# A change to a kernel

A Trainium2 kernel in Tile for eight cores. Each change is traced through the code before it is run; then its result is given, and at the end why.

## The inputs

From the reference program:

~~~python
kernel_name = 'mk_cond_resid_d1_seqx_r2_6301cc'
_drawn_inputs = setup_float32
def setup_float32(seed: int=0):
    np.random.seed(seed)
    _w = jnp.asarray
    def _rec_inputs():
        import jax
        import jax.numpy as jnp
        _rk = jax.random.key(0)
        x = -0.0002928 + 1 * jax.random.normal(jax.random.fold_in(_rk, 1), (8, 512, 512), jnp.float32)
        _lenS = 512 - jax.random.randint(jax.random.fold_in(_rk, 7), (8,), 0, max(1, 512 // 4) + 1, jnp.int32)
        _lenS2 = 512 - jax.random.randint(jax.random.fold_in(_rk, 8), (8,), 0, max(1, 512 // 4) + 1, jnp.int32)
        cond_1024 = 0.0061147 + 1.02565 * jax.random.normal(jax.random.fold_in(_rk, 11), (8, 512), jnp.float32)
        return (x, cond_1024)
    x, cond_1024 = _rec_inputs()
    def _L0_cond_setup():
        import jax, jax.numpy as jnp
        import numpy as np
        D_MODEL = 512
        NUM_HEADS = 16
        HEAD_DIM = D_MODEL // NUM_HEADS
        def _split_heads(t):
            B, S, _ = t.shape
            return t.reshape(B, S, NUM_HEADS, HEAD_DIM).transpose(0, 2, 1, 3)
        key = jax.random.key(0)
        ks = jax.random.split(key, 8)
        B, S = (4, 512)
        scale = 1.0 / np.sqrt(D_MODEL)
        return {'x': jax.random.normal(ks[0], (B, S, D_MODEL), jnp.float32), 'tokens': jax.random.normal(ks[1], (B, 1, D_MODEL), jnp.float32), 'Wq': jax.random.normal(ks[2], (D_MODEL, D_MODEL), jnp.float32) * scale, 'bq': jnp.zeros((D_MODEL,), jnp.float32), 'Wk': jax.random.normal(ks[3], (D_MODEL, D_MODEL), jnp.float32) * scale, 'bk': jnp.zeros((D_MODEL,), jnp.float32), 'Wv': jax.random.normal(ks[4], (D_MODEL, D_MODEL), jnp.float32) * scale, 'bv': jnp.zeros((D_MODEL,), jnp.float32)}
    _L0_cond_all = _L0_cond_setup()
    _L0_cond_in = {k: v for k, v in _L0_cond_all.items() if k in ('Wq', 'bq', 'Wk', 'bk', 'Wv', 'bv')}
    del _L0_cond_all
    return {'x': x, 'cond_1024': cond_1024, 'L0_cond_Wq': _L0_cond_in['Wq'], 'L0_cond_bq': _L0_cond_in['bq'], 'L0_cond_Wk': _L0_cond_in['Wk'], 'L0_cond_bk': _L0_cond_in['bk'], 'L0_cond_Wv': _L0_cond_in['Wv'], 'L0_cond_bv': _L0_cond_in['bv']}
def setup_float32(seed=0):
    import zlib
    import numpy as np
    out = dict(_drawn_inputs(seed))
    spreads = {'L0_cond_bq': (0.0, 0.38), 'L0_cond_bk': (0.0, 0.8), 'L0_cond_bv': (0.0, 0.1)}
    factors = {}
    for name, (base, spread) in spreads.items():
        noise = np.random.default_rng([zlib.crc32(name.encode()), seed]).standard_normal(out[name].shape)
        drawn = base * np.exp(spread * noise) if base else spread * noise
        out[name] = jnp.asarray(drawn.astype(out[name].dtype))
    for name, factor in factors.items():
        out[name] = (out[name] * factor).astype(out[name].dtype)
    return out
def setup_inputs():
    return {k: jnp.asarray(v).astype(jnp.bfloat16) for k, v in setup_float32(0).items()}
~~~

## The kernel

This version passes the check below.

~~~python
import math
import concourse.bass as bass
from concourse import mybir
from concourse.libnrt import (
    PhysicalAddress,
    get_dma_mask_from_physical,
    logical_to_physical_core_id,
)
from concourse.masks import make_identity
BF = mybir.dt.bfloat16
F32 = mybir.dt.float32
ACT = mybir.ActivationFunctionType
ALU = mybir.AluOpType
ENG = mybir.EngineType
R = 8
S = 512
D = 512
H = 16
HD = 32
P = 128
NT = S // P
NG = 4
ARMS = 128
C2 = 2 * P
def input_shard_spec():
    return {}
def _peer(arm, rank):
    lg = arm.logical - arm.logical % 8 + rank
    phys = logical_to_physical_core_id(lg, node_id_4=arm.node_id_4, trn_type="TRN2")
    return PhysicalAddress.from_phys(phys, node_id=arm.node_id_4)
def _mask(arm, src, dst):
    return get_dma_mask_from_physical(_peer(arm, src).phys, _peer(arm, dst).phys)
def kernel(tc, ins, outs):
    nc = tc.nc
    x, cond = ins["x"], ins["cond_1024"]
    wq, wk, wv = ins["L0_cond_Wq"], ins["L0_cond_Wk"], ins["L0_cond_Wv"]
    bq, bv = ins["L0_cond_bq"], ins["L0_cond_bv"]
    ov = outs[0][:, :, :].rearrange("r (t p) d -> p t r d", p=P)
    scale = 1.0 / math.sqrt(HD)
    with (
        tc.sbuf_pool(name="const", bufs=1) as const,
        tc.sbuf_pool(name="work", bufs=3) as work,
        tc.sbuf_pool(name="probs", bufs=20) as probs,
        tc.psum_pool(name="ps_s", bufs=3) as ps_s,
        tc.psum_pool(name="ps_m", bufs=2) as ps_m,
    ):
        recv_a = [const.tile([P, R, 2, C2], BF, name=f"recv_a{k}") for k in range(2)]
        recv_b = [const.tile([P, R, C2], BF, name=f"recv_b{k}") for k in range(NT)]
        xT = [const.tile([P, NT, S // 2], BF, name=f"xT{k}") for k in range(2)]
        w0T = [const.tile([P, NT, P], BF, name=f"w0T{k}") for k in range(2)]
        wqT = const.tile([P, NT, D - P], BF, name="wqT")
        wkT = const.tile([P, NT, D - P], BF, name="wkT")
        wvT = const.tile([P, NT, D], BF, name="wvT")
        w0 = const.tile([P, 2, D], BF, name="w0")
        xs = const.tile([P, NT, D], BF, name="xs")
        bvb = const.tile([P, D], BF, name="bvb")
        xb = const.tile([P, NT, D], F32, name="xb")
        tT = const.tile([P, NT], BF, name="tT")
        bqT = const.tile([P, NT], BF, name="bqT")
        vsb = [const.tile([P, NT, H // 2, HD + 1], BF, name=f"vsb{c}") for c in range(2)]
        ident = const.tile([P, P], BF, name="ident")
        junk = const.tile([P, S], BF, name="junk")
        dummy = const.tile([P, 1], F32, name="dummy")
        def piece_a(q):
            return recv_a[q // 2][:, 0, q % 2]
        h = S // 2
        with tc.manual_schedule(engines={ENG.SP, ENG.Pool}):
            nc.sync.dma_start(w0[:, 1], wk[0:P, :])
            nc.gpsimd.dma_start(w0[:, 0], wq[0:P, :])
            for arm in tc.SwitchCoreId([ENG.SP, ENG.Pool], n=ARMS):
                me = arm.logical % R
                nc.sync.dma_start_transpose(xT[0][:], x[me, 0:h])
                nc.sync.dma_start_transpose(xT[1][:], x[me, h:])
                nc.gpsimd.dma_start(
                    tT[:], cond[me].rearrange("(t p) -> p t", p=P), allow_slow_non_contiguous=True
                )
            nc.gpsimd.dma_start(bqT[:], bq[:].rearrange("(t p) -> p t", p=P), allow_slow_non_contiguous=True)
            nc.sync.dma_start_transpose(wkT[:], wk[P:D, :])
            nc.sync.dma_start_transpose(wqT[:], wq[P:D, :])
            nc.sync.dma_start_transpose(wvT[:], wv[:, :])
            for arm in tc.SwitchCoreId([ENG.SP], n=ARMS):
                nc.sync.dma_start(xs[:], x[arm.logical % R].rearrange("(t p) d -> p t d", p=P))
            nc.sync.dma_start(bvb[:], bv[:].partition_broadcast(P))
        nc.vector.memset(junk[:], 0.0)
        nc.vector.memset(dummy[:], 0.0)
        make_identity(nc, ident[:])
        nc.scalar.activation(dummy[:], dummy[:], ACT.Exp)
        for c in range(2):
            nc.gpsimd.memset(vsb[c][:, :, :, HD : HD + 1], 1.0)
        for t in range(NT):
            nc.gpsimd.tensor_tensor(xb[:, t], xs[:, t], bvb[:], op=ALU.add)
        qT = [[const.tile([P, h], BF, name=f"qT{g}_{k}") for k in range(2)] for g in range(NG)]
        kT = [[const.tile([P, h], BF, name=f"kT{g}_{k}") for k in range(2)] for g in range(NG)]
        pts = {}
        def w_cols(n, g):
            if g == 0:
                return w0T[n]
            return (wqT, wkT)[n][:, :, (g - 1) * P : g * P]
        def proj(n, g, k):
            w = w_cols(n, g)
            ps = ps_m.tile([P, h], F32, name="ps", tag="m")
            for kt in range(NT):
                nc.tensor.matmul(ps[:], w[:, kt], xT[k][:, kt], start=kt == 0, stop=kt == NT - 1)
            if n:
                if g == 0 and k == 0:
                    nc.scalar.copy(kT[g][k][:], ps[:])
                else:
                    nc.vector.tensor_copy(kT[g][k][:], ps[:])
            else:
                nc.vector.tensor_scalar(qT[g][k][:], ps[:], qb[:, g : g + 1], None, op0=ALU.add)
        def proj_k(g):
            for k in range(2):
                proj(1, g, k)
        def proj_q(g):
            for k in range(2):
                proj(0, g, k)
        def bias_q(g0, g1):
            if g0 == 0:
                pb = ps_s.tile([P, 2, NT, P], F32, name="s")[:, 0, 0]
            else:
                pb = ps_m.tile([P, NG], F32, name="pb", tag="m")
            for g in range(g0, g1):
                w = w_cols(0, g)
                for kt in range(NT):
                    nc.tensor.matmul(pb[:, g : g + 1], w[:, kt], tT[:, kt : kt + 1], start=kt == 0, stop=kt == NT - 1)
            nc.vector.scalar_tensor_tensor(
                qb[:, g0:g1], bqT[:, g0:g1], 2.0, pb[:, g0:g1], op0=ALU.mult, op1=ALU.add
            )
        def proj_v(t, c):
            cs = slice(c * C2, (c + 1) * C2)
            ts = slice((t % 2) * P, (t % 2 + 1) * P)
            pv = ps_m.tile([P, C2], F32, name="pv", tag="m")
            for kt in range(NT):
                nc.tensor.matmul(pv[:], xT[t // 2][:, kt, ts], wvT[:, kt, cs], start=kt == 0, stop=kt == NT - 1)
            nc.vector.tensor_copy(vsb[c][:, t, :, 0:HD], pv[:].rearrange("p (h d) -> p h d", d=HD))
        def score_mms(i, s, kts):
            g, q = divmod(i, NT)
            for kt in kts:
                for hh in range(4):
                    r = slice(hh * HD, (hh + 1) * HD)
                    nc.tensor.matmul(
                        s[hh // 2][:, hh % 2, kt],
                        kT[g][kt // 2][r, (kt % 2) * P : (kt % 2 + 1) * P],
                        qT[g][q // 2][r, (q % 2) * P : (q % 2 + 1) * P],
                        start=True,
                        stop=True,
                        skip_group_check=True,
                    )
        def score_tiles(i):
            pts[i] = [probs.tile([P, 2, NT, P], BF, name="pt") for _ in range(2)]
            return [ps_s.tile([P, 2, NT, P], F32, name="s") for _ in range(2)]
        def scores(i):
            s = score_tiles(i)
            score_mms(i, s, range(NT))
            for j in range(2):
                nc.scalar.activation(pts[i][j][:], s[j][:], ACT.Exp, scale=scale)
        def weigh(i):
            g, q = divmod(i, NT)
            acc = ps_m.tile([P, 4, HD + 1], F32, name="acc", tag="m")
            for hh in range(4):
                for kt in range(NT):
                    nc.tensor.matmul(
                        acc[:, hh],
                        pts[i][hh // 2][:, hh % 2, kt],
                        vsb[g // 2][:, kt, 4 * (g % 2) + hh],
                        start=kt == 0,
                        stop=kt == NT - 1,
                        skip_group_check=True,
                    )
            rec = work.tile([P, 4, 1], F32, name="rec")
            nc.vector.reciprocal(rec[:], acc[:, :, HD : HD + 1])
            tmp = work.tile([P, 4, HD], F32, name="tmp")
            nc.vector.tensor_tensor(tmp[:], acc[:, :, 0:HD], rec[:].broadcast_to([P, 4, HD]), op=ALU.mult)
            dst = piece_a(q) if g < 2 else recv_b[q][:, 0]
            nc.vector.tensor_tensor(
                dst[:, (g % 2) * P : (g % 2 + 1) * P],
                tmp[:].rearrange("p h d -> p (h d)"),
                xb[:, q, g * P : (g + 1) * P],
                op=ALU.add,
            )
        qb = const.tile([P, NG], F32, name="qb")
        with tc.collective(replica_groups=[list(range(R))], shared_outs=[t[:] for t in recv_a + recv_b], sems=7) as cc:
            done = cc.sems[6]
            def exchange(slot, mine, slots, whole, stores):
                for arm in tc.SwitchCoreId([ENG.Pool, ENG.SP], n=ARMS):
                    me = arm.logical % R
                    if me:
                        to = _peer(arm, 0)
                        cc.remote_dma(
                            slots(me),
                            mine,
                            remote_sem=cc.sems[slot],
                            pid=to.pnc,
                            routing_id=to.rid,
                            dma_engine_mask=_mask(arm, me, 0),
                            local_sem=done,
                        )
                        cc.wait_inc(
                            done,
                            bin(_mask(arm, me, 0)).count("1"),
                            acquire_for_writing=[mine],
                            block_collective=slot == 5,
                        )
                    else:
                        if slot == 0:
                            cc.wait_entry_barrier(synchronizes=[t[:] for t in recv_a + recv_b])
                        n = sum(bin(_mask(arm, r, 0)).count("1") for r in range(1, R))
                        cc.wait_inc(cc.sems[slot], n, acquire=[whole])
                        for dst, src in stores:
                            nc.sync.dma_start(dst, src)
            def send_a(k):
                exchange(
                    k,
                    recv_a[k][:, 0].rearrange("p t c -> p (t c)"),
                    lambda r: recv_a[k][:, r].rearrange("p t c -> p (t c)"),
                    recv_a[k][:],
                    [(ov[:, 2 * k + t, :, 0:C2], recv_a[k][:, :, t]) for t in range(2)],
                )
            def send_b(q):
                exchange(2 + q, recv_b[q][:, 0], lambda r: recv_b[q][:, r], recv_b[q][:], [(ov[:, q, :, C2:D], recv_b[q][:])])
            with tc.manual_schedule(engines={ENG.PE, ENG.Activation}):
                warm = ps_m.tile([P, S], F32, name="warm", tag="m")
                def spin(n):
                    for _ in range(n):
                        nc.tensor.matmul(warm[:], junk[:, 0:P], junk[:], start=True, stop=True)
                spin(5)
                for n in (1, 0):
                    tp = ps_s.tile([P, 2, NT, P], BF, name="s")
                    for kt in range(NT):
                        nc.tensor.transpose(tp[:, 0, kt], w0[:, n, kt * P : (kt + 1) * P], ident[:])
                    nc.vector.tensor_copy(w0T[n][:], tp[:, 0])
                    spin(1)
                proj(1, 0, 0)
                bias_q(0, 1)
                proj(0, 0, 0)
                s0 = score_tiles(0)
                score_mms(0, s0, range(2))
                for j in range(2):
                    nc.scalar.activation(pts[0][j][:, :, 0:2], s0[j][:, :, 0:2], ACT.Exp, scale=scale)
                proj(1, 0, 1)
                score_mms(0, s0, range(2, NT))
                for j in range(2):
                    nc.scalar.activation(pts[0][j][:, :, 2:], s0[j][:, :, 2:], ACT.Exp, scale=scale)
                proj(0, 0, 1)
                plan = {
                    0: [(proj_k, 1)],
                    1: [(bias_q, 1, NG), (proj_q, 1)],
                    2: [(proj_v, 0, 0), (proj_v, 1, 0)],
                    3: [(proj_v, 2, 0), (proj_v, 3, 0)],
                    4: [(weigh, 0), (weigh, 1), (weigh, 2)],
                    5: [(proj_k, 2), (weigh, 3)],
                    6: [(proj_q, 2)],
                    7: [(weigh, 4), (weigh, 5), (send_a, 0), (weigh, 6)],
                    8: [(weigh, 7), (send_a, 1), (proj_v, 0, 1)],
                    9: [(proj_k, 3), (proj_v, 1, 1)],
                    10: [(proj_q, 3)],
                    11: [(proj_v, 2, 1), (proj_v, 3, 1), (weigh, 8)],
                    12: [(weigh, 9), (weigh, 10)],
                    13: [(weigh, 12), (send_b, 0), (weigh, 11)],
                    14: [(weigh, 13), (send_b, 1)],
                    15: [(weigh, 14), (send_b, 2), (weigh, 15), (send_b, 3)],
                }
                for w in range(NG * NT):
                    if w + 1 < NG * NT:
                        scores(w + 1)
                    for f, *a in plan[w]:
                        f(*a)
~~~

## The check

Each version is built for the chip and then run in the instruction-level simulator with its race detector on. The run must end, and the outputs must be finite and agree with the reference within bounds. A version can fail by a data race, a semaphore race, a deadlock, NaN or inf, wrong values, a read of memory that it has not written, or a refusal by the build. The simulator fills memory that was never written with NaN and refuses most reads of bytes that still belong to an earlier tile. Tile gives a tile its slot at its first write; tiles of one tag take their slots in the order in which the code first writes them, while other ready work may be reordered; a deadlock over slots is found when the kernel is built. The race detector takes semaphore waits and drains, with what follows from them, as order. Queue order serves between TensorE's matmuls and transposes, except in the row-tile case below; on another engine it does not order a compute instruction's write after an earlier compute instruction's read, whatever the distance. It also counts as data races, when nothing orders them, two engines on one PSUM bank and 32-partition quadrant, reads included; two matmuls from different row tiles of one tiling mode into one bank and quadrant; and two Pool instructions in which different Q7 cores both read or both write the same 16 partitions, the cores being counted from each operand's start partition. A wait on an engine's compute instruction covers its earlier compute instructions. Most reads of SBUF or PSUM bytes last written under another tensor's name are refused, padding included.

## Change 1, to the kernel above

~~~diff
--- before.py
+++ after.py
@@ -66,7 +66,8 @@
         h = S // 2
         with tc.manual_schedule(engines={ENG.SP, ENG.Pool}):
             nc.sync.dma_start(w0[:, 1], wk[0:P, :])
-            nc.gpsimd.dma_start(w0[:, 0], wq[0:P, :])
+            nc.scalar.dma_start(w0[:, 0], wq[0:P, :])
+            make_identity(nc, ident[:])
             for arm in tc.SwitchCoreId([ENG.SP, ENG.Pool], n=ARMS):
                 me = arm.logical % R
                 nc.sync.dma_start_transpose(xT[0][:], x[me, 0:h])
@@ -83,7 +84,6 @@
             nc.sync.dma_start(bvb[:], bv[:].partition_broadcast(P))
         nc.vector.memset(junk[:], 0.0)
         nc.vector.memset(dummy[:], 0.0)
-        make_identity(nc, ident[:])
         nc.scalar.activation(dummy[:], dummy[:], ACT.Exp)
         for c in range(2):
             nc.gpsimd.memset(vsb[c][:, :, :, HD : HD + 1], 1.0)
@@ -96,18 +96,18 @@
             if g == 0:
                 return w0T[n]
             return (wqT, wkT)[n][:, :, (g - 1) * P : g * P]
-        def proj(n, g, k):
+        def proj(n, g, k, lo=0, hi=h):
             w = w_cols(n, g)
-            ps = ps_m.tile([P, h], F32, name="ps", tag="m")
+            ps = ps_m.tile([P, hi - lo], F32, name="ps", tag="m")
             for kt in range(NT):
-                nc.tensor.matmul(ps[:], w[:, kt], xT[k][:, kt], start=kt == 0, stop=kt == NT - 1)
+                nc.tensor.matmul(ps[:], w[:, kt], xT[k][:, kt, lo:hi], start=kt == 0, stop=kt == NT - 1)
             if n:
                 if g == 0 and k == 0:
                     nc.scalar.copy(kT[g][k][:], ps[:])
                 else:
                     nc.vector.tensor_copy(kT[g][k][:], ps[:])
             else:
-                nc.vector.tensor_scalar(qT[g][k][:], ps[:], qb[:, g : g + 1], None, op0=ALU.add)
+                nc.vector.tensor_scalar(qT[g][k][:, lo:hi], ps[:], qb[:, g : g + 1], None, op0=ALU.add)
         def proj_k(g):
             for k in range(2):
                 proj(1, g, k)
@@ -229,15 +229,16 @@
                     for kt in range(NT):
                         nc.tensor.transpose(tp[:, 0, kt], w0[:, n, kt * P : (kt + 1) * P], ident[:])
                     nc.vector.tensor_copy(w0T[n][:], tp[:, 0])
-                    spin(1)
+                spin(1)
                 proj(1, 0, 0)
+                proj(0, 0, 0, 0, P)
                 bias_q(0, 1)
-                proj(0, 0, 0)
                 s0 = score_tiles(0)
                 score_mms(0, s0, range(2))
                 for j in range(2):
                     nc.scalar.activation(pts[0][j][:, :, 0:2], s0[j][:, :, 0:2], ACT.Exp, scale=scale)
                 proj(1, 0, 1)
+                proj(0, 0, 0, P, h)
                 score_mms(0, s0, range(2, NT))
                 for j in range(2):
                     nc.scalar.activation(pts[0][j][:, :, 2:], s0[j][:, :, 2:], ACT.Exp, scale=scale)
~~~

### Trace

1. The hunks, in order.
 - Input block: the load of `w0[:, 0]` moves from `nc.gpsimd` to `nc.scalar`. `make_identity(nc, ident[:])` moves into the SP/Pool manual block, after that load.
 - The later `make_identity` line goes away.
 - `proj` gains `lo=0, hi=h`. Its PSUM tile becomes `[P, hi - lo]` under tag "m", its moving operand `xT[k][:, kt, lo:hi]`, and its q output `qT[g][k][:, lo:hi]`.
 - `spin(1)` leaves the `for n in (1, 0)` loop and runs once after it.
 - `proj(0, 0, 0)` is split. `proj(0, 0, 0, 0, P)` now stands before `bias_q(0, 1)`, and `proj(0, 0, 0, P, h)` follows `proj(1, 0, 1)`. Touched: `qb`, `qT[0][0]`, and tags "m" and "s".

2. The load on the ACT queue: is it legal? It is a plain copy, BF16 to BF16, from `wq[0:P, :]` into 128 partitions of SBUF. The Trainium skill's DMA page says that DMAs issued from ACT are HWDGE and suit plain loads, while casts and accumulation need GpSimd. Neither is present. The destination `w0[:, 0]` keeps its name, and its first reader is the transpose with n = 0, which Tile links to this DMA by tile history. ACT is not among the engines of that manual block, so no hand-written place on ACT is disturbed. Nothing wrong here.

3. The moved `make_identity`: does anything read `ident` earlier? The readers are the `nc.tensor.transpose(..., ident[:])` calls, far below. The writer still comes first in the code, under the same name. `ident` is created above the block. Pool now builds it before the `tT` and `bqT` loads, and none of those touch `ident`. The helper's body is not printed; its call is unchanged.

4. The range in `proj`, by numbers. With the default, `hi - lo` = 256 and the tile is 128 x 256 F32, 1024 bytes per partition, as before. For `(0, P)` it is 512 bytes, and for `(P, h)` also 512 bytes; both fit one 2 KiB bank. Slots of tag "m" take the size of the largest, `warm` at 2048 bytes, so the pool stays at 2 banks. Tag "s" is 128 x 1024 F32 = 4096 bytes, 2 banks, times 3 = 6. The sum is 8 banks, unchanged. Matmul shapes: stationary `w[:, kt]` [128, 128], moving [128, 128], output [128, 128]. These agree. In the k branch the calls use the defaults, so `kT[g][k][:]` still matches `ps[:]`.

5. `spin(1)` once instead of twice: `warm` is only a sink for dummy matmuls and nothing reads it. Slots: `warm` takes one "m" slot, `proj(1, 0, 0)` the other, and `proj(0, 0, 0, 0, P)` needs `warm` released. Its last access is the single spin before these calls in PE order, so it is released. No cycle there.

6. Does `qT[0][0]` get all 256 columns before each read? `score_mms(0, s0, range(2))` has i = 0, so g = 0 and q = 0. It reads `qT[0][0][r, 0:128]`, and kT columns 0..255 of `kT[0][0]`. `score_mms(0, s0, range(2, NT))` again reads q columns 0..127. Columns 128..255 are first read by `scores(1)`, q = 1, in the main loop, after `proj(0, 0, 0, P, h)`. Tile i = 2 uses `qT[0][1]`, written by `proj(0, 0, 1)`. Columns are covered.

7. The order of `qb`: who writes it before the first reader? `qb = const.tile([P, NG], F32, name="qb")` only names it. The only writer in the printed kernel is in `bias_q`: `nc.vector.scalar_tensor_tensor(qb[:, g0:g1], ...)`. The first reader is in `proj` with n = 0: `nc.vector.tensor_scalar(qT[g][k][:, lo:hi], ps[:], qb[:, g : g + 1], None, op0=ALU.add)`.

8. Run the new sequence by hand.
 - `proj(1, 0, 0)`: n = 1, takes the `nc.scalar.copy` branch, no `qb`.
 - `proj(0, 0, 0, 0, P)`: four matmuls into a 128-column tile, then `tensor_scalar` with `qb[:, 0:1]`. Writes to `qb` so far: none.
 - `bias_q(0, 1)`: four matmuls into `pb[:, 0:1]`, then the write of `qb[:, 0:1]`.
 Before the change, `bias_q(0, 1)` stood ahead of `proj(0, 0, 0)`, so the write came first.

9. Could scheduling put the write ahead? The second manual block names only PE and Activation, so Vector work may be reordered when ready. But dependencies are drawn from the order in which the code traces accesses: the read of `qb[:, 0:1]` is traced first, and the later write becomes a write after a read, which must follow it. The reordering covers independent ready work, not this pair. The late write therefore cannot feed the early read.

10. Could another name have filled those bytes? `qb` is its own const tile with `bufs=1`, and no memset or DMA in the printed lines targets it. A tile gets its slot at its first write, and here the first access is a read. So the read meets bytes that were never written under that name. If it were carried out, NaN fill would enter `qT[0][0][:, 0:128]` and then the first scores; the unwritten read itself precedes that spread.

11. The remaining places. The `pb` slot from `ps_s`: two `tp` tiles, then `pb`, then two s tiles through 3 slots. `tp` is evacuated by `tensor_copy`, so slots return. `proj(0, 0, 0, P, h)` runs after `bias_q(0, 1)`, so its `qb` read is good. The exchanges and their semaphores are untouched.

12. Weighing: one fault, certain on every schedule, sits in the prologue on every core. `tensor_scalar` consumes `qb[:, 0:1]` before `scalar_tensor_tensor` first writes it. No race is met earlier, since the pair is ordered, only in the wrong direction. The forecast is a failure as a read of unwritten memory; NaN would be its consequence rather than its first sign.

Verdict before the run: it reads memory that it has not written, or goes out of bounds (chance of passing: 3 in 100).

### Result

The version read memory that it had not written, or went out of bounds.

~~~text
concourse.bass_interp.WorkerFailure: Worker process crashed during simulation: 1 (exit code 1), 2 (exit code 1), 3 (exit code 1), 4 (exit code 1), 5 (exit code 1), 6 (exit code 1), 7 (exit code 1), 8 (exit code 1)
Worker 1 raised RuntimeError: Attempt to read data for sbuf tensor qb_686 (id: 46) accessed memory that's uninitialized
(The other workers' errors are in this exception's `raised`, and on stderr.)
~~~

## Trying a fix

Step 8 found this fault: the uninitialized sbuf tensor qb_686 (id: 46) is `qb`, read by `proj(0, 0, 0, 0, P)` before `bias_q(0, 1)`. The repair swaps these two calls. In `plan[1]`, `bias_q` already precedes `proj_q`, so no other call needs moving.

~~~diff
--- before.py
+++ after.py
@@ -232,6 +232,6 @@
                 spin(1)
                 proj(1, 0, 0)
+                bias_q(0, 1)
                 proj(0, 0, 0, 0, P)
-                bias_q(0, 1)
                 s0 = score_tiles(0)
                 score_mms(0, s0, range(2))
~~~

The write of `qb[:, 0:1]` is now traced before all three q projections of group 0, so Tile makes each `tensor_scalar` wait for it. Tags "m" and "s" keep 2 + 6 banks, and their first writes form no cycle. The split halves of `qT[0][0]` cover all columns before `scores(1)`. The remaining risk is a second fault hidden by the early stop, such as one from the moved `make_identity`; it looks small. Chance of passing: 92 in 100.

The patched version passed the check.

The run confirms that writing `qb[:, 0:1]` first cures the fault with the other hunks in place; no run tested them singly, and the patched version was not run on a chip. Given up is the place of the first q matmuls ahead of the bias matmuls in PE order. Another place to mend is inside `proj`: keep its four matmuls first and trace only the `tensor_scalar` after `bias_q(0, 1)`.

## Why change 1 failed

The deciding rule comes from the message and the code: tracked dependencies follow the traced order, so a tile needs a write placed before its first read. In the passing kernel `bias_q(0, 1)` stood ahead of `proj(0, 0, 0)`.

A chip would be harmed too (not run): the add would take whatever bytes stood in SBUF as the query bias of `qT[0][0][:, 0:128]`, and the scores of query tile 0 for heads 0 to 3 would be wrong unless those bytes happened to hold the right bias.

The trace in hindsight. The forecast was right. Steps 7 and 8 decided it, and step 9 closed the way out through rescheduling. Recounted: 8 PSUM banks (3 x 2 plus 2 x 1), 512-byte halves in `proj`, and q columns 0 to 127 for both parts of `score_mms(0, ...)`; all agree. The patched version passes with the moved load, the moved `make_identity`, the single `spin(1)` and the split `proj` together, which bears out steps 2 to 6 and 11 for the simulator. Step 3 rested on the unprinted body of `make_identity`. The trace named no second fault, and none showed.

To carry over. When a producing call and a consuming call trade places in traced code, look for the first writer of each tile that the consumer reads, small per-partition scalars such as a bias column included; tracked dependencies keep the written order and do not mend a read placed before the first write.
